# A change to a kernel

A Trainium2 kernel in raw Bass. Each change is traced through the code before it is run; then its result is given, and at the end why.

## The inputs

The reference program's inputs, by name, type and shape:

~~~text
x: float32 [6250, 128]
src: int32 [100000]
dst: int32 [100000]
edge_attr_128: float32 [100000, 128]
edge_attr_16: float32 [100000, 16]
edge_weight: float32 [100000]
L0_gnn_Wm1: float32 [306, 128]
L0_gnn_bm1: float32 [128]
L0_gnn_Wm2: float32 [128, 128]
L0_gnn_bm2: float32 [128]
L0_gnn_Wm3: float32 [128, 128]
L0_gnn_bm3: float32 [128]
L0_gnn_Wu1: float32 [256, 128]
L0_gnn_bu1: float32 [128]
L0_gnn_Wu2: float32 [128, 128]
L0_gnn_bu2: float32 [128]
L0_gnn_Wi1: float32 [128, 128]
L0_gnn_bi1: float32 [128]
L0_gnn_Wi2: float32 [128, 128]
L0_gnn_bi2: float32 [128]
L1_gnn_att_w: float32 [1, 384]
L1_gnn_att_b: float32 [1]
~~~

## The kernel

This version passes the check below. Parts that the changes do not touch are left out, as marked.

~~~python
N, E, H = 6250, 100000, 128
P = 128
NB = 49
NP = NB * P
ME = 512
M = 196
LASTB = E - ME
MASKED = (M * ME - E) // 4
TR = 6400
K = 4
RAD = 50
GRP = 4
W = 128
TOP = NP - W
NE, NGP, NOD = 6, 3, 6
FORCE = None
def edge0(m):
    return min(m * ME, LASTB)
class Plan:
    SEMS = {}
    def __init__(self, nc, ctx, prefix):
        self.nc, self.ctx, self.prefix = nc, ctx, prefix
        self.queues = {k: [] for k in ("pe", "act", "dve", "pool", "sp")}
        self.counts, self.owner = {}, {}
    def op(self, eng, fn, *waits, inc=None, n=1):
        if inc is not None:
            if inc not in self.counts:
                self.SEMS[self.prefix + inc] = self.ctx.enter_context(self.nc.semaphore(self.prefix + inc))
                self.counts[inc], self.owner[inc] = 0, eng
            assert self.owner[inc] == eng, inc
            self.counts[inc] += n
        self.queues[eng].append((fn, [w for w in waits if w is not None], inc, n))
        return self.at(inc) if inc is not None else None
    def at(self, inc):
        return (self.prefix + inc, self.counts[inc]) if inc in self.counts else None
    def run(self, eng, e, seen):
        for fn, waits, inc, n in self.queues[eng]:
            for name, value in waits:
                if seen.get(name, 0) < value:
                    e.wait_ge(self.SEMS[name], value)
                    seen[name] = value
            ins = fn()
            if inc is not None:
                ins.then_inc(self.SEMS[self.prefix + inc], n)
def gnn_kernel(nc, A, out):
# ... lines 46 to 49 left out
    ALU, ACT, AX = mybir.AluOpType, mybir.ActivationFunctionType, mybir.AxisListType
    V, S, T, G, SP = nc.vector, nc.scalar, nc.tensor, nc.gpsimd, nc.sync
    COEFF = -0.5 / (10.0 / 49.0) ** 2
    ctx = ExitStack()
    with ctx:
        pc = Plan(nc, ctx, "c_")
        op = pc.op
        def sb(name, shape, dt=f32):
            return ctx.enter_context(nc.sbuf_tensor(name, shape, dt))
        def dr(name, shape, dt=f32):
            return nc.dram_tensor(name, shape, dt, kind="Internal").ap()
        class Region:
            def __init__(self, name, size):
                self.t, self.size, self.off = sb(name, [P, size]), size, 0
            def take(self, shape, dt=f32):
                n = 1
                for k in shape:
                    n *= k
                words = n if dt != bf16 else n // 2
                assert self.off + words <= self.size
                v = self.t[:, self.off:self.off + words]
                self.off += words
                if dt != f32:
                    v = v.bitcast(dt)
                if len(shape) == 2:
                    v = v.rearrange("p (a b) -> p a b", a=shape[0])
                if len(shape) == 3:
                    v = v.rearrange("p (a b c) -> p a b c", a=shape[0], b=shape[1])
                return v
        banks = [ctx.enter_context(nc.psum_tensor(f"bank{i}", [P, 512], f32)) for i in range(8)]
# ... lines 80 to 82 left out
        acch, acce = ra.t[:, 0:NP], ra.t[:, NP:2 * NP]
        cst = sb("cst", [P, 264])
        ident, iota = cst[:, 0:128], cst[:, 128:256]
        thr, wcol, dummy, noff = (cst[:, 256 + i:257 + i] for i in range(4))
        identb = sb("identb", [P, P], bf16)
        iotab = sb("iotab", [P, P], bf16)
        onesb = sb("onesb", [P, P], bf16)
        zerob = sb("zerob", [P, 160], bf16)
        lo = {k: sb("lo_" + k, [P, 4, M]) for k in "sd"}
        hi = {k: sb("hi_" + k, [P, 4, M]) for k in "sd"}
# ... lines 93 to 95 left out
        ce = sb("ce", [P, 4, M])
        baser = sb("baser", [1, M + 1], i32)
        wm1a = sb("wm1a", [P, 2, H])
        wc = [sb(f"wc{i}", [P, H]) for i in range(2)]
        wm2 = sb("wm2", [P, H])
# ... lines 101 to 108 left out
        bm2r = sb("bm2r", [P, 4, H], bf16)
        attw = sb("attw", [P, 3, H])
        attb = sb("attb", [P, 1])
# ... lines 112 to 118 left out
        ring = Region("ring", 17000)
        ptab, qtab = dr("ptab", [NP, 3 * H], bf16), dr("qtab", [NP, 3 * H], bf16)
# ... lines 121 to 136 left out
        ring.off = 0
        def load(dst, src, eng="sp", name="ld"):
            e = {"sp": SP, "act": S}[eng]
            return op(eng, lambda: e.dma_start(dst, src), inc=f"{name}_{eng}", n=16)
# ... lines 141 to 174 left out
        wld, cld = pc.at("ld_sp"), pc.at("cst_act")
        def zero_tables(pl, k):
            for i in range(K):
                for j in range(5):
                    v = tabs[k][i].rearrange("(p r) c -> p (r c)", p=P)[:, j * 1280:(j + 1) * 1280]
                    z = pl.op("sp", lambda v=v: SP.dma_start(v, zerof), z0, inc="tz", n=16)
            return z
# ... lines 182 to 292 left out
        tabdone = [pc.at("pt0"), pc.at("pt1")]
# ... lines 294 to 296 left out
        op("pe", lambda: T.matmul(banks[7][:, 0:NB], zerob[:, 0:P], zerob[:, 0:NB], start=True, stop=False,
                                  skip_group_check=True), wready, inc="acc0")
        def tail_norm(pl, state):
            def dv(fn, *w):
                state["dv"] = pl.op("dve", fn, state.get("dv"), *w, inc="nd")
                return state["dv"]
            def ac(fn, *w):
                return pl.op("act", fn, *w, inc="na")
            def rstd(o):
                d = dv(lambda: V.tensor_scalar(o[:, :], mv[:, :, 1], 1e-5, None, ALU.add))
                a = ac(lambda: S.activation(o[:, :], o[:, :], ACT.Sqrt), d)
                return dv(lambda: V.reciprocal(o[:, :], o[:, :]), a)
            return dv, ac, rstd
# ... lines 310 to 334 left out
        def image_scale(dv, ac):
            d = dv(lambda: V.tensor_scalar(nb[1][:, :], nb[1][:, :], 1e-30, None, ALU.max))
            a = ac(lambda: S.activation(nb[2][:, :], nb[1][:, :], ACT.Sqrt), d)
            a = ac(lambda: S.activation(nb[4][:, :], nb[2][:, :], ACT.Tanh), a)
            dv(lambda: V.reciprocal(nb[5][:, :], nb[2][:, :]), a)
            dv(lambda: V.tensor_tensor(nb[5][:, :], nb[5][:, :], nb[4][:, :], ALU.mult))
            dv(lambda: V.tensor_scalar(nb[4][:, :], nb[4][:, :], 1e-15, None, ALU.max))
            dv(lambda: V.reciprocal(nb[4][:, :], nb[4][:, :]))
            dv(lambda: V.tensor_scalar(nb[4][:, :], nb[4][:, :], 0.996, 1.0, ALU.mult, ALU.min))
            dv(lambda: V.tensor_tensor(nb[5][:, :], nb[5][:, :], nb[4][:, :], ALU.mult))
        def radial_load(pl, g, wb, free):
            h = GRP // 2
            for half in range(2):
                for c in range(h):
                    e0 = edge0(g * GRP + half * h + c)
                    t = pl.op("sp", lambda half=half, c=c, e0=e0: SP.dma_start(
                        wb[64 * half:64 * half + 64, c, :],
                        A["edge_weight"][e0:e0 + ME].rearrange("(o e) -> o e", o=1).to_broadcast([64, ME])), free,
                        inc=f"wb{g % 2}", n=16)
            return t
        def radial(pl, wb, rd, loaded, free):
            a = pl.op("act", lambda: S.activation(wb, wb, ACT.Square, bias=noff), loaded, inc="rsq")
            return pl.op("act", lambda: S.activation(rd.rearrange("p c (s e) -> p c e s", s=4),
                                                     wb.rearrange("p c (e s) -> p c e s", s=4), ACT.Exp, scale=COEFF), a, free,
                         inc="rex")
        pf = Plan(nc, ctx, "f_")
        fo = pf.op
        rx.off = rt.off = ra.off = ring.off = 0
        gp = [rx.take([4, 3 * H], bf16) for _ in range(NGP)]
        rad = [rx.take([2, ME]) for _ in range(2)]
        wbc = [rx.take([2, ME]) for _ in range(2)]
        qw = [ring.take([3 * H], bf16) for _ in range(3)]
        ea = [ring.take([4, H]) for _ in range(NE)]
        prod = ring.take([4, H])
        ohd = [ring.take([4, W]) for _ in range(NOD)]
        ohl = [ring.take([4, P], bf16) for _ in range(2)]
        ohh = [ring.take([4, P], bf16) for _ in range(3)]
        ohtd = [ring.take([4, P], bf16) for _ in range(2)]
        ohts = [ring.take([8, P], bf16) for _ in range(2)]
        ohlf = [ring.take([4, P]) for _ in range(2)]
        sel = [ring.take([4, P]) for _ in range(2)]
        idf = ring.take([4])
        idx = [ring.take([4], i32) for _ in range(3)]
        mk = ring.take([4, 52])
        oha = [ring.take([4, NB]) for _ in range(2)]
        lg, at = [ring.take([4]) for _ in range(2)], [ring.take([4]) for _ in range(2)]
        bwin = [ring.take([4], bf16) for _ in range(3)]
        at0 = ring.off
        h1 = [ring.take([ME]) for _ in range(2)]
        val = [ring.take([4, H]) for _ in range(2)]
        ring.off = at0
        nu, nt_, nz, nr = [[ring.take([2, H]) for _ in range(2)] for _ in range(4)]
        assert ring.off == at0 + 2048
        rs = [ring.take([4, H]) for _ in range(3)]
        tch = [ra.t[:, i * 2048:(i + 1) * 2048].rearrange("p (k b f) -> p k b f", k=K, b=4) for i in range(3)]
        sup = xT.rearrange("p (b f) -> p b f", b=NB)
        TN = M + 4
        N5 = TN + 29
        PLAIN = N5 + 17 + 3 - M
        items = [("A", m) for m in range(M)] + [("B", m) for m in range(PLAIN)]
        late = 0
        for m in range(PLAIN, M):
            items.append(("BA", m))
            while late * (M - PLAIN) < PLAIN * (m - PLAIN + 1):
                items.append(("T", late))
                late += 1
        k = {}
        free = {}
        def base(e, m):
            return e.value_load(baser[0:1, m:m + 1], min_val=0, max_val=TOP)
        z = fo("pool", lambda: G.memset(ra.t[:, :], 0.0), tz, b3, *start, inc="zacc")
        for r in range(3):
            fo("dve", lambda r=r: V.memset(ohh[r], 0.0), *start, *tabdone, inc="zh")
            zh = pf.at("zh")
            k["ohh", r - 3] = fo("dve", lambda r=r: V.memset(ohh[r][:, :, NB:NB + 3], 1.0), zh, inc="zh")
        def prefetch(i):
            if i >= len(items) or items[i][0] == "T":
                return
            m = items[i][1]
            e0, v = edge0(m), ea[i % NE]
            k["ea", i] = fo("sp", lambda: SP.dma_start(
                v, A["edge_attr_128"][e0:e0 + ME, :].rearrange("(p s) f -> p s f", s=4)), *tabdone,
                *k.get(("eafree", i - NE), ()), inc=f"ea{i % NE}", n=16)
        def gather(i):
            if i >= len(items) or items[i][0] != "A":
                return
            m, v = items[i][1], gp[i % NGP]
            for s in range(4):
                k["gp", i] = fo("pool", lambda s=s: G.indirect_dma_start(
                    out=v[:, s, :], out_offset=None, in_=ptab[:, :],
                    in_offset=bass.IndirectOffsetOnAxis(ap=gis[:, s, m:m + 1], axis=0)),
                    cols, *tabdone, pc.at("xt"), k.get(("h1p", i - NGP)), inc=f"gp{i % NGP}", n=16)
        def s0(i):
            kind, m = items[i]
            src = "d" if kind == "A" else "s"
            if kind == "A":
                v = ea[i % NE]
                k["dot"] = fo("dve", lambda: V.tensor_tensor(prod, v, attw[:, 2:3, :].to_broadcast([P, 4, H]), ALU.mult),
                              k["ea", i], k.get("ce"), inc="dot")
                k["eafree", i] = [k["dot"]]
                q = qw[i % 3]
                k["qw", i] = fo("sp", lambda: SP.dma_start(q, qtab[bass.ds(base(SP, m), W), :]), *tabdone,
                                k.get(("h1p", i - 3)), inc=f"qw{i % 3}", n=16)
            elif kind in ("BA", "T"):
                q = bwin[i % 3]
                k["bw", i] = fo("sp", lambda: SP.dma_start(q, btab[bass.ds(base(SP, m), W), :]), k["btab"],
                                k.get(("gat", i - 3)), inc=f"bw{i % 3}", n=16)
            o, l, h = ohd[i % NOD], ohl[i % 2], ohh[i % 3]
            for s in range(4):
                k["od", i] = fo("dve", lambda s=s: V.tensor_scalar(o[:, s, :], iota, rel[:, s, m:m + 1], None, ALU.is_equal),
                                k.get(("odfree", i - NOD)), *start, inc="od")
            for s in range(4):
                fo("dve", lambda s=s: V.tensor_scalar(l[:, s, :], iotab[:, :], lo[src][:, s, m:m + 1], None, ALU.is_equal),
                   *k.get(("olfree", i - 2), ()), inc="ol")
            for s in range(4):
                k["oh", i] = fo("dve", lambda s=s: V.tensor_scalar(h[:, s, 0:NB], iotab[:, 0:NB], hi[src][:, s, m:m + 1], None,
                                                                   ALU.is_equal), k.get(("ohh", i - 3)),
                                *k.get(("ohhfree", i - 3), ()), inc="ol")
            if kind == "A":
                k["ce"] = fo("dve", lambda: V.tensor_reduce(ce[:, :, m], prod, AX.X, ALU.add), k["dot"], inc="ce")
        def s1(i):
            kind, m = items[i]
            o, l, h = ohd[i % NOD], ohl[i % 2], ohh[i % 3]
            if kind != "A":
                bk = banks[1][:, :].bitcast(bf16).rearrange("p (a e) -> p a e", a=8)
                n = 4 if kind == "T" else 8
                for s in range(n):
                    w = l[:, s, :] if s < 4 else h[:, s - 4, :]
                    p = fo("pe", lambda s=s, w=w: T.transpose(bk[:, s, :], w, identb[:, :]), k["oh", i], free.get(1), inc="ots")
                ot = ohts[i % 2]
                free[1] = k["ots", i] = fo("act", lambda: S.copy(ot[:, 0:n, :], bk[:, 0:n, :]), p, k.get(("otsfree", i - 2)),
                                           inc="otsc")
            if kind != "B":
                for s in range(4):
                    p2 = fo("pe", lambda s=s: T.transpose(banks[3][:, s * P:(s + 1) * P], o[:, s, :], ident), k["od", i],
                            free.get(3), inc="otd")
                k["odfree", i] = p2
                od = ohtd[i % 2]
                free[3] = k["otd", i] = fo("act", lambda: S.copy(od.rearrange("p s e -> p (s e)"), banks[3][:, :]), p2,
                                           k.get(("otdfree", i - 2)), inc="otdc")
            if kind != "T":
                bank, c0_ = (banks[7], 0) if kind == "A" else (banks[0], 0)
                for s in range(4):
                    p = fo("pe", lambda s=s: T.matmul(bank[:, c0_:c0_ + NB], l[:, s, :], h[:, s, 0:NB], start=False, stop=False,
                                                      skip_group_check=True), k["oh", i], inc="cnt")
            k["olfree", i] = [p]
            k["ohhfree", i] = [p]
            if kind in ("BA", "T"):
                f = ohlf[i % 2]
                k["olf", i] = fo("act", lambda: S.copy(f, l), k["oh", i], k.get(("smm", i - 2)), inc="olf")
                k["olfree", i] = [p, k["olf", i]]
        def s2(i):
            kind, m = items[i]
            if kind == "A":
                g, od, q, hh = gp[i % NGP], ohtd[i % 2], qw[i % 3], h1[i % 2]
                half, c = divmod(m % GRP, GRP // 2)
                rd = rad[(m // GRP) % 2]
                fo("pe", lambda: T.matmul(banks[1][:, :], wc[half][:, :], rd[:, c, :], start=True, stop=False,
                                          skip_group_check=True), k["rad", m // GRP], free.get(1), inc="h1p")
                for u in range(3):
                    k["otdfree", i] = fo("pe", lambda u=u: T.matmul(
                        banks[1][:, :], q[:, u * H:(u + 1) * H], od.rearrange("p s e -> p (s e)"), start=False, stop=False,
                        skip_group_check=True), k["otd", i], k["qw", i], inc="h1p")
                for s in range(4):
                    for u in range(3):
                        p = fo("pe", lambda s=s, u=u: T.matmul(banks[1][:, s * P:(s + 1) * P], g[:, s, u * H:(u + 1) * H],
                                                               identb[:, :], start=False, stop=(u == 2),
                                                               skip_group_check=True), k["gp", i], inc="h1p")
                k["h1p", i] = k["radused", m // GRP] = p
                free[1] = k["h1", i] = fo("act", lambda: S.activation(hh, banks[1][:, :], ACT.Silu), p, k.get(("h2p", i - 2)),
                                          inc="h1")
                return
            ot, od, h = ohts[i % 2], ohtd[i % 2], ohh[i % 3]
            if kind != "T":
                sl = sel[i % 2]
                for s in range(4):
                    for u in range(2):
                        p = fo("pe", lambda s=s, u=u: T.matmul(
                            banks[2][:, s * P:(s + 1) * P], ot[:, 4 * u + s, :], ot[:, 4 * u + s, :],
                            start=(s == 0 and u == 0), stop=(u == 1), skip_group_check=True), k["ots", i], free.get(2),
                            inc="selp")
                k["otsfree", i] = p
                free[2] = k["sel", i] = fo("act", lambda: S.activation(sl.rearrange("p s e -> p (s e)"), banks[2][:, :],
                                                                       ACT.Relu, bias=neg4[:, :]), p, k.get(("rp", i - 2)),
                                           neg4z, inc="sel")
            if kind != "B":
                bw = bwin[i % 3]
                for s in range(4):
                    for u in range(3):
                        fo("pe", lambda s=s, u=u: T.matmul(banks[7][:, s * 52:s * 52 + NB], ot[:, s, :], abp[:, 0, u, :],
                                                           start=(s == 0 and u == 0), stop=(u == 2), skip_group_check=True),
                           k["ots", i], k["abp"], free.get(7), inc="gat")
                for s in range(4):
                    p = fo("pe", lambda s=s: T.matmul(banks[7][:, s * 52 + NB:s * 52 + 52], od[:, s, :], bw[:, 0:3],
                                                      start=False, stop=True, skip_group_check=True), k["otd", i], k["bw", i],
                           inc="gat")
                k["otsfree", i] = k["otdfree", i] = k["gat", i] = p
                lgi, ati, oi = lg[i % 2], at[i % 2], oha[i % 2]
                free[7] = d = fo("dve", lambda: V.tensor_tensor(mk, banks[7][:, 0:208].rearrange("p (s b) -> p s b", s=4),
                                                                h[:, :, 0:52], ALU.mult), p, k.get("mkr"), inc="mk")
                k["mkr"] = d = fo("dve", lambda: V.tensor_reduce(lgi, mk, AX.X, ALU.add), d, k.get(("at", i - 2)), inc="mk")
                d = fo("dve", lambda: V.tensor_tensor(lgi, lgi, ce[:, :, m], ALU.add), d, inc="mk")
                k["at", i] = a = fo("act", lambda: S.activation(ati, lgi, ACT.Sigmoid, bias=attb[:, :]), d,
                                    k.get(("oha", i - 2)), inc="at")
                k["atdve", i] = a
        def s2b(i):
            if items[i][0] not in ("BA", "T"):
                return
            ati, oi, h = at[i % 2], oha[i % 2], ohh[i % 3]
            k["oha", i] = fo("dve", lambda: V.tensor_tensor(
                oi, h[:, :, 0:NB], ati.rearrange("p (s o) -> p s o", o=1).to_broadcast([P, 4, NB]), ALU.mult), k["at", i],
                k.get(("smm", i - 2)), inc="oha")
            k["ohhfree", i] = k.get(("ohhfree", i), []) + [k["oha", i]]
        def s3(i):
            kind, m = items[i]
            if kind == "A":
                hh, v = h1[i % 2], val[i % 2]
                fo("pe", lambda: T.matmul(banks[2][:, :], onesb[:, :], bm2r[:, :, :].rearrange("p s f -> p (s f)"), start=True,
                                          stop=False, skip_group_check=True), free.get(2), inc="h2p")
                for s in range(4):
                    p = fo("pe", lambda s=s: T.matmul(banks[2][:, s * P:(s + 1) * P], hh[:, s * P:(s + 1) * P], wm2[:, :],
                                                      start=False, stop=True, skip_group_check=True), k["h1", i], inc="h2p")
                k["h2p", i] = p
                free[2] = k["h2", i] = fo("act", lambda: S.activation(v.rearrange("p s f -> p (s f)"), banks[2][:, :], ACT.Silu),
                                          p, k.get(("w", i - 2)), inc="h2")
                return
            if kind != "B":
                f, oi = ohlf[i % 2], oha[i % 2]
                for s in range(4):
                    k["smm", i] = k["sdone"] = fo("pe", lambda s=s: T.matmul(
                        banks[0][:, 98:147], f[:, s, :], oi[:, s, :], start=False, stop=False, skip_group_check=True),
                        k["olf", i], k["oha", i], inc="smm")
            if kind == "T":
                return
            v, o, sl, r, ix = ea[i % NE], ohd[i % NOD], sel[i % 2], rs[state["nsc"] % 3], idx[state["nsc"] % 3]
            j = state["nsc"]
            state["nsc"] += 1
            for s in range(4):
                fo("pe", lambda s=s: T.matmul(banks[4][:, 0:W], v[:, s, :], o[:, s, :], start=(s == 0), stop=(s == 3),
                                              skip_group_check=True), k["ea", i], k["od", i], *free.get(4, ()), inc="rp")
            for s in range(4):
                fo("pe", lambda s=s: T.matmul(banks[4][:, 128 + s:129 + s], sl[:, s, :], wcol, start=False, stop=True,
                                              skip_group_check=True), k["sel", i], inc="rp")
            p1 = pf.at("rp")
            for s in range(4):
                p = fo("pe", lambda s=s: T.matmul(banks[5][:, s * P:(s + 1) * P], sl[:, s, :], v[:, s, :], start=(s == 0),
                                                  stop=True, skip_group_check=True), free.get(5), inc="rp")
            k["rp", i] = k["odfree", i] = p
            k["eafree", i] = [p]
            gone = [k.get(("sc", j - 3, s)) for s in range(4)]
            free[5] = a = fo("act", lambda: S.copy(r.rearrange("p s f -> p (s f)"), banks[5][:, :]), p, *gone, k.get("wlast"),
                             inc="rs")
            k["idf"] = d = fo("dve", lambda: V.scalar_tensor_tensor(out=idf, in0=banks[4][:, 128:132], scalar=thr,
                                                                    in1=mds[:, :, m], op0=ALU.is_lt, op1=ALU.mult), p1,
                              k.get("idx"), inc="idf")
            k["idx"] = x = fo("dve", lambda: V.tensor_scalar(ix, idf, dummy, None, ALU.add), d, *gone, inc="idx")
            def add():
                w = acce[:, bass.ds(base(V, m), W)]
                return V.tensor_tensor(w, w, banks[4][:, 0:W], ALU.add)
            k["acce"] = e = fo("dve", add, p1, z, k.get("acce"), inc="acce")
            free[4] = [d, e]
            for s in range(4):
                tb = tabs["s"][s]
                k["sc", j, s] = fo("pool", lambda s=s, tb=tb: G.indirect_dma_start(
                    out=tb[:, :], out_offset=bass.IndirectOffsetOnAxis(ap=ix[:, s:s + 1], axis=0), in_=r[:, s, :],
                    in_offset=None, compute_op=ALU.add), a, x, tz, k.get(("sc", j - 1, s)), inc=f"sc{s}", n=16)
        def s4(i):
            kind, m = items[i]
            if kind != "A":
                return
            v, o = val[i % 2], ohd[i % NOD]
            for s in range(4):
                p = fo("pe", lambda s=s: T.matmul(banks[4][:, 0:W], v[:, s, :], o[:, s, :], start=(s == 0), stop=(s == 3)),
                       k["h2", i], *free.get(4, ()), inc="w")
            k["w", i] = k["wlast"] = k["odfree", i] = p
            def add():
                w = acch[:, bass.ds(base(V, m), W)]
                return V.tensor_tensor(w, w, banks[4][:, 0:W], ALU.add)
            k["acch"] = d = fo("dve", add, p, z, k.get("acch"), inc="acch")
            free[4] = [d]
        pairs = [list(range(2 * j, min(2 * j + 2, NB))) for j in range(25)]
        def n0(j):
            bl = pairs[j]
            for u, b in enumerate(bl):
                fo("pe", lambda u=u, b=b: T.matmul(banks[3][:, u * P:(u + 1) * P], xT[:, b * P:(b + 1) * P], wu1[:, 0, :],
                                                   start=(u == 0), stop=False, skip_group_check=True), free.get(3), k["acch"],
                   inc="n0")
                fo("pe", lambda u=u: T.matmul(banks[3][:, u * P:(u + 1) * P], onesb[:, :], bias3[:, 2, :], start=False,
                                              stop=False, skip_group_check=True), inc="n0")
                p = fo("pe", lambda u=u, b=b: T.matmul(banks[3][:, u * P:(u + 1) * P], acch[:, b * P:(b + 1) * P], w31[:, :],
                                                       start=False, stop=True, skip_group_check=True), inc="n0")
            t = nz[j % 2]
            for u, b in enumerate(bl):
                d = fo("dve", lambda u=u, b=b: V.scalar_tensor_tensor(
                    out=t[:, u, :], in0=vbc[:, :], scalar=acc[:, 1, b:b + 1], in1=banks[3][:, u * P:(u + 1) * P], op0=ALU.mult,
                    op1=ALU.add), p, k["cntd"], k.get(("nu", j - 2)), k["wlast"], inc="nz")
            free[3] = d
            o, n = nu[j % 2], len(bl)
            k["nu", j] = fo("act", lambda: S.activation(o[:, 0:n, :], t[:, 0:n, :], ACT.Silu), d, k.get(("n1", j - 2)),
                            inc="nu")
        def n1(j):
            bl, o, t = pairs[j], nu[j % 2], nt_[j % 2]
            for u in range(len(bl)):
                p = fo("pe", lambda u=u: T.transpose(banks[6][:, u * P:(u + 1) * P], o[:, u, :], ident), k["nu", j],
                       free.get(6), inc="n1")
            k["n1", j] = p
            n = len(bl)
            free[6] = k["nt", j] = fo("dve", lambda: V.tensor_copy(t[:, 0:n, :], banks[6][:, 0:n * P].rearrange(
                "p (u f) -> p u f", u=n)), p, k.get(("n2", j - 2)), inc="nt")
        def n2(j):
            n, t, r = len(pairs[j]), nt_[j % 2], nr[j % 2]
            k["n2", j] = p = fo("pe", lambda: T.matmul(banks[7][:, 0:n * P], w21[:, :], t[:, 0:n, :], start=True, stop=True),
                                k["nt", j], free.get(7), inc="n2")
            free[7] = k["nr", j] = fo("act", lambda: S.activation(r[:, 0:n, :], banks[7][:, 0:n * P].rearrange(
                "p (u f) -> p u f", u=n), ACT.Silu, bias=b21[:, :]), p, k.get(("n3", j - 2)), inc="nr")
# ... lines 650 to 667 left out
        def n5(b):
            d = fdv(lambda: V.tensor_scalar(x_sb[:, b, :], x_sb[:, b, :], mv[:, b, 0:1], nb[0][:, b:b + 1], ALU.subtract,
                                            ALU.mult))
            fdv(lambda: V.tensor_tensor_reduce(out=junk, in0=x_sb[:, b, :], in1=x_sb[:, b, :], scale=1.0, scalar=0.0,
                                               op0=ALU.mult, op1=ALU.add, accum_out=nb[1][:, b:b + 1]))
            for j in range(2):
                fdv(lambda j=j: V.tensor_tensor_reduce(out=junk, in0=x_sb[:, b, :], in1=attw[:, j, :], scale=1.0, scalar=0.0,
                                                       op0=ALU.mult, op1=ALU.add, accum_out=ab[j][:, b:b + 1]))
        def nodes(t):
            if t == TN:
                k["cntd"] = fo("dve", lambda: V.tensor_copy(acc[:, 1, :], banks[7][:, 0:NB]), pf.at("cnt"), inc="cntd")
                free[7] = k["cntd"]
                for b0 in range(0, full, 12):
                    fo("sp", lambda b0=b0: SP.dma_start(x_sb[:, b0:b0 + 12, :], A["x"][b0 * P:(b0 + 12) * P, :].rearrange(
                        "(b p) f -> p b f", p=P)), k["h1p", M - 1], k["rad", M // GRP - 1], inc="x", n=16)
                zz = fo("dve", lambda: V.memset(x_sb[96:128, full, :], 0.0), k["h1p", M - 1], k["rad", M // GRP - 1],
                        inc="cntd")
                k["x"] = fo("sp", lambda: SP.dma_start(x_sb[0:N - full * P, full, :], A["x"][full * P:N, :]), zz, inc="x",
                            n=16)
            for c, f in ((3, n3), (2, n2), (1, n1), (0, n0)):
                if 0 <= t - TN - c < 25:
                    f(t - TN - c)
            if t == N5 - 1:
                frstd(nb[0])
            if N5 <= t < N5 + 17:
                for b in range(3 * (t - N5), min(3 * (t - N5) + 3, NB)):
                    n5(b)
            if t == N5 + 17:
                log_scale(fdv, fac)
                d = k["abp"] = fdv(lambda: V.tensor_copy(bt[:, :, 0:3], abp[:, 1, :, :].rearrange("p k b -> p b k")))
                k["btab"] = fo("sp", lambda: SP.dma_start(btab.rearrange("(b p) c -> p b c", p=P), bt[:, :, :]), d, inc="bt",
                               n=16)
        def radials(t):
            g, r = divmod(t + 6, GRP)
            if r == 0 and 0 <= g < M // GRP:
                k["wb", g] = radial_load(pf, g, wbc[g % 2], k.get(("rad", g - 2)) or pc.at("xt"))
            g, r = divmod(t + 2, GRP)
            if r == 0 and 0 <= g < M // GRP:
                k["rad", g] = radial(pf, wbc[g % 2], rad[g % 2], k["wb", g], k.get(("radused", g - 2)))
        st6, junk = sb("st6", [P, 2, 6]), prod[:, 0, :]
        neg4 = sb("neg4", [P, 1])
        neg4z = fo("dve", lambda: V.memset(neg4[:, :], -4.0), inc="neg4")
        ni = len(items)
        for t in range(-6, ni + 5):
            for c, f in ((4, s4), (3, s3), (2, s2), (1, s1)):
                if 0 <= t - c < ni:
                    f(t - c)
            if 0 <= t < ni:
                s0(t)
            if 0 <= t - 2 < ni:
                s2b(t - 2)
            nodes(t)
            radials(t)
            if t + 2 >= 0:
                prefetch(t + 2)
            if t + 1 >= 0:
                gather(t + 1)
        dv, ac, rstd = fdv, fac, frstd
        state["dv"] = pf.at("acce")
        dv(lambda: V.tensor_copy(acc[:, 0, :], banks[0][:, 0:NB]), pf.at("cnt"), pf.at("smm"), k.get("idx"), k.get("mkr"))
        dv(lambda: V.tensor_scalar(rcnt[:, :, :], acc[:, 0:2, :], 1.0, None, ALU.max))
        dv(lambda: V.reciprocal(rcnt[:, :, :], rcnt[:, :, :]))
        dv(lambda: V.tensor_scalar(acc[:, 2, :], banks[0][:, 98:147], 1.0, None, ALU.add))
        dv(lambda: V.tensor_tensor(nb[3][:, :], nb[3][:, :], acc[:, 2, :], ALU.mult))
        ready = state["dv"]
        sq = None
        sdone = [k["sc", M - 1, s] for s in range(4)]
        for q in range(13):
            n = min(4, NB - 4 * q)
            tc_ = tch[q % 3]
            for i in range(K):
                tt = fo("sp", lambda i=i, q=q, n=n, tc_=tc_: SP.dma_start(
                    tc_[:, i, 0:n, :], tabs["s"][i][4 * q * P:(4 * q + n) * P, :].rearrange("(b p) f -> p b f", p=P)),
                    *sdone, ready, k.get(("tc", q - 3)), inc=f"tc{q % 3}", n=16)
            bk, bd = banks[1 + q % 2], banks[5 + q % 2]
            for u in range(n):
                p2 = fo("pe", lambda u=u, q=q, bd=bd: T.transpose(bd[:, u * P:(u + 1) * P], acce[:, (4 * q + u) * P:
# ... lines 745 to 800 left out
        def body(name, e):
            seen = {}
            pc.run(name, e, seen)
            e.wait_ge(Plan.SEMS[flag[0]], flag[1])
            ok = e.value_load(baser[0:1, M:M + 1], min_val=0, max_val=1)
            with e.If(ok == 1):
                pf.run(name, e, dict(seen))
            with e.Else():
                pg.run(name, e, dict(seen))
        @block.sync
        def _(e):
            body("sp", e)
        @block.gpsimd
        def _(e):
            body("pool", e)
        @block.scalar
        def _(e):
            body("act", e)
        @block.vector
        def _(e):
            body("dve", e)
        @block.tensor
        def _(e):
            body("pe", e)
_INS = ['x', 'src', 'dst', 'edge_attr_128', 'edge_weight', 'L0_gnn_Wm1', 'L0_gnn_bm1', 'L0_gnn_Wm2', 'L0_gnn_bm2',
# ... lines 826 to 840 left out
def kernel(**inputs):
# ... lines 842 to 847 left out
    for name in _INS + ["consts"]:
        a = consts() if name == "consts" else _np.ascontiguousarray(inputs[name])
        arrays[f"in_{name}"] = a
        args[name] = nc.dram_tensor(f"in_{name}", a.shape, _mybir.dt.from_np(a.dtype), kind="ExternalInput").ap()
    out = nc.dram_tensor("out_0", (6250, 128), _mybir.dt.float32, kind="ExternalOutput").ap()
# ... lines 853 to 856 left out
~~~

## The check

Each version is built for the chip and then run in the instruction-level simulator with its race detector on. The run must end, and the outputs must be finite and agree with the reference within bounds. A version can fail by a data race, a semaphore race, a deadlock, NaN or inf, wrong values, a read of memory that it has not written, or a refusal by the build. The simulator fills memory that was never written with NaN and refuses most reads of bytes that still belong to an earlier tile.

## Change 1, to the kernel above

~~~diff
--- before.py
+++ after.py
@@ -12,7 +12,7 @@
 GRP = 4
 W = 128
 TOP = NP - W
-NE, NGP, NOD = 6, 3, 6
+NE, NGP, NOD = 5, 3, 6
 FORCE = None
 def edge0(m):
     return min(m * ME, LASTB)
@@ -352,8 +352,9 @@
                         A["edge_weight"][e0:e0 + ME].rearrange("(o e) -> o e", o=1).to_broadcast([64, ME])), free,
                         inc=f"wb{g % 2}", n=16)
             return t
-        def radial(pl, wb, rd, loaded, free):
-            a = pl.op("act", lambda: S.activation(wb, wb, ACT.Square, bias=noff), loaded, inc="rsq")
+        def radial_square(pl, wb, loaded):
+            return pl.op("act", lambda: S.activation(wb, wb, ACT.Square, bias=noff), loaded, inc="rsq")
+        def radial(pl, wb, rd, a, free):
             return pl.op("act", lambda: S.activation(rd.rearrange("p c (s e) -> p c e s", s=4),
                                                      wb.rearrange("p c (e s) -> p c e s", s=4), ACT.Exp, scale=COEFF), a, free,
                          inc="rex")
@@ -367,9 +368,9 @@
         ea = [ring.take([4, H]) for _ in range(NE)]
         prod = ring.take([4, H])
         ohd = [ring.take([4, W]) for _ in range(NOD)]
-        ohl = [ring.take([4, P], bf16) for _ in range(2)]
-        ohh = [ring.take([4, P], bf16) for _ in range(3)]
-        ohtd = [ring.take([4, P], bf16) for _ in range(2)]
+        ohl = [ring.take([4, P], bf16) for _ in range(4)]
+        ohh = [ring.take([4, P], bf16) for _ in range(4)]
+        ohtd = [ring.take([4, P], bf16) for _ in range(3)]
         ohts = [ring.take([8, P], bf16) for _ in range(2)]
         ohlf = [ring.take([4, P]) for _ in range(2)]
         sel = [ring.take([4, P]) for _ in range(2)]
@@ -388,7 +389,7 @@
         rs = [ring.take([4, H]) for _ in range(3)]
         tch = [ra.t[:, i * 2048:(i + 1) * 2048].rearrange("p (k b f) -> p k b f", k=K, b=4) for i in range(3)]
         sup = xT.rearrange("p (b f) -> p b f", b=NB)
-        TN = M + 4
+        TN = M + 6
         N5 = TN + 29
         PLAIN = N5 + 17 + 3 - M
         items = [("A", m) for m in range(M)] + [("B", m) for m in range(PLAIN)]
@@ -403,10 +404,10 @@
         def base(e, m):
             return e.value_load(baser[0:1, m:m + 1], min_val=0, max_val=TOP)
         z = fo("pool", lambda: G.memset(ra.t[:, :], 0.0), tz, b3, *start, inc="zacc")
-        for r in range(3):
+        for r in range(4):
             fo("dve", lambda r=r: V.memset(ohh[r], 0.0), *start, *tabdone, inc="zh")
             zh = pf.at("zh")
-            k["ohh", r - 3] = fo("dve", lambda r=r: V.memset(ohh[r][:, :, NB:NB + 3], 1.0), zh, inc="zh")
+            k["ohh", r - 4] = fo("dve", lambda r=r: V.memset(ohh[r][:, :, NB:NB + 3], 1.0), zh, inc="zh")
         def prefetch(i):
             if i >= len(items) or items[i][0] == "T":
                 return
@@ -418,7 +419,9 @@
         def gather(i):
             if i >= len(items) or items[i][0] != "A":
                 return
-            m, v = items[i][1], gp[i % NGP]
+            m, v, q = items[i][1], gp[i % NGP], qw[i % 3]
+            k["qw", i] = fo("sp", lambda: SP.dma_start(q, qtab[bass.ds(base(SP, m), W), :]), *tabdone,
+                            k.get(("h1p", i - 3)), inc=f"qw{i % 3}", n=16)
             for s in range(4):
                 k["gp", i] = fo("pool", lambda s=s: G.indirect_dma_start(
                     out=v[:, s, :], out_offset=None, in_=ptab[:, :],
@@ -432,29 +435,26 @@
                 k["dot"] = fo("dve", lambda: V.tensor_tensor(prod, v, attw[:, 2:3, :].to_broadcast([P, 4, H]), ALU.mult),
                               k["ea", i], k.get("ce"), inc="dot")
                 k["eafree", i] = [k["dot"]]
-                q = qw[i % 3]
-                k["qw", i] = fo("sp", lambda: SP.dma_start(q, qtab[bass.ds(base(SP, m), W), :]), *tabdone,
-                                k.get(("h1p", i - 3)), inc=f"qw{i % 3}", n=16)
             elif kind in ("BA", "T"):
                 q = bwin[i % 3]
                 k["bw", i] = fo("sp", lambda: SP.dma_start(q, btab[bass.ds(base(SP, m), W), :]), k["btab"],
                                 k.get(("gat", i - 3)), inc=f"bw{i % 3}", n=16)
-            o, l, h = ohd[i % NOD], ohl[i % 2], ohh[i % 3]
+            o, l, h = ohd[i % NOD], ohl[i % 4], ohh[i % 4]
+            for s in range(4):
+                fo("dve", lambda s=s: V.tensor_scalar(l[:, s, :], iotab[:, :], lo[src][:, s, m:m + 1], None, ALU.is_equal),
+                   *k.get(("olfree", i - 4), ()), inc="ol")
+            for s in range(4):
+                k["oh", i] = fo("dve", lambda s=s: V.tensor_scalar(h[:, s, 0:NB], iotab[:, 0:NB], hi[src][:, s, m:m + 1], None,
+                                                                   ALU.is_equal), k.get(("ohh", i - 4)),
+                                *k.get(("ohhfree", i - 4), ()), inc="ol")
             for s in range(4):
                 k["od", i] = fo("dve", lambda s=s: V.tensor_scalar(o[:, s, :], iota, rel[:, s, m:m + 1], None, ALU.is_equal),
                                 k.get(("odfree", i - NOD)), *start, inc="od")
-            for s in range(4):
-                fo("dve", lambda s=s: V.tensor_scalar(l[:, s, :], iotab[:, :], lo[src][:, s, m:m + 1], None, ALU.is_equal),
-                   *k.get(("olfree", i - 2), ()), inc="ol")
-            for s in range(4):
-                k["oh", i] = fo("dve", lambda s=s: V.tensor_scalar(h[:, s, 0:NB], iotab[:, 0:NB], hi[src][:, s, m:m + 1], None,
-                                                                   ALU.is_equal), k.get(("ohh", i - 3)),
-                                *k.get(("ohhfree", i - 3), ()), inc="ol")
             if kind == "A":
                 k["ce"] = fo("dve", lambda: V.tensor_reduce(ce[:, :, m], prod, AX.X, ALU.add), k["dot"], inc="ce")
         def s1(i):
             kind, m = items[i]
-            o, l, h = ohd[i % NOD], ohl[i % 2], ohh[i % 3]
+            o, l, h = ohd[i % NOD], ohl[i % 4], ohh[i % 4]
             if kind != "A":
                 bk = banks[1][:, :].bitcast(bf16).rearrange("p (a e) -> p a e", a=8)
                 n = 4 if kind == "T" else 8
@@ -469,9 +469,9 @@
                     p2 = fo("pe", lambda s=s: T.transpose(banks[3][:, s * P:(s + 1) * P], o[:, s, :], ident), k["od", i],
                             free.get(3), inc="otd")
                 k["odfree", i] = p2
-                od = ohtd[i % 2]
+                od = ohtd[i % 3]
                 free[3] = k["otd", i] = fo("act", lambda: S.copy(od.rearrange("p s e -> p (s e)"), banks[3][:, :]), p2,
-                                           k.get(("otdfree", i - 2)), inc="otdc")
+                                           k.get(("otdfree", i - 3)), inc="otdc")
             if kind != "T":
                 bank, c0_ = (banks[7], 0) if kind == "A" else (banks[0], 0)
                 for s in range(4):
@@ -479,32 +479,35 @@
                                                       skip_group_check=True), k["oh", i], inc="cnt")
             k["olfree", i] = [p]
             k["ohhfree", i] = [p]
-            if kind in ("BA", "T"):
-                f = ohlf[i % 2]
+        def s3c(i):
+            if items[i][0] in ("BA", "T"):
+                f, l = ohlf[i % 2], ohl[i % 4]
                 k["olf", i] = fo("act", lambda: S.copy(f, l), k["oh", i], k.get(("smm", i - 2)), inc="olf")
-                k["olfree", i] = [p, k["olf", i]]
+                k["olfree", i] = k["olfree", i] + [k["olf", i]]
         def s2(i):
             kind, m = items[i]
             if kind == "A":
-                g, od, q, hh = gp[i % NGP], ohtd[i % 2], qw[i % 3], h1[i % 2]
+                g, od, q, hh = gp[i % NGP], ohtd[i % 3], qw[i % 3], h1[i % 2]
+                bi = (1, 5)[i % 2]
+                bk = banks[bi]
                 half, c = divmod(m % GRP, GRP // 2)
                 rd = rad[(m // GRP) % 2]
-                fo("pe", lambda: T.matmul(banks[1][:, :], wc[half][:, :], rd[:, c, :], start=True, stop=False,
-                                          skip_group_check=True), k["rad", m // GRP], free.get(1), inc="h1p")
+                fo("pe", lambda: T.matmul(bk[:, :], wc[half][:, :], rd[:, c, :], start=True, stop=False,
+                                          skip_group_check=True), k["rad", m // GRP], free.get(bi), inc="h1p")
                 for u in range(3):
                     k["otdfree", i] = fo("pe", lambda u=u: T.matmul(
-                        banks[1][:, :], q[:, u * H:(u + 1) * H], od.rearrange("p s e -> p (s e)"), start=False, stop=False,
+                        bk[:, :], q[:, u * H:(u + 1) * H], od.rearrange("p s e -> p (s e)"), start=False, stop=False,
                         skip_group_check=True), k["otd", i], k["qw", i], inc="h1p")
                 for s in range(4):
                     for u in range(3):
-                        p = fo("pe", lambda s=s, u=u: T.matmul(banks[1][:, s * P:(s + 1) * P], g[:, s, u * H:(u + 1) * H],
+                        p = fo("pe", lambda s=s, u=u: T.matmul(bk[:, s * P:(s + 1) * P], g[:, s, u * H:(u + 1) * H],
                                                                identb[:, :], start=False, stop=(u == 2),
                                                                skip_group_check=True), k["gp", i], inc="h1p")
                 k["h1p", i] = k["radused", m // GRP] = p
-                free[1] = k["h1", i] = fo("act", lambda: S.activation(hh, banks[1][:, :], ACT.Silu), p, k.get(("h2p", i - 2)),
+                free[bi] = k["h1", i] = fo("act", lambda: S.activation(hh, bk[:, :], ACT.Silu), p, k.get(("h2p", i - 2)),
                                           inc="h1")
                 return
-            ot, od, h = ohts[i % 2], ohtd[i % 2], ohh[i % 3]
+            ot, od, h = ohts[i % 2], ohtd[i % 3], ohh[i % 4]
             if kind != "T":
                 sl = sel[i % 2]
                 for s in range(4):
@@ -529,18 +532,17 @@
                                                       start=False, stop=True, skip_group_check=True), k["otd", i], k["bw", i],
                            inc="gat")
                 k["otsfree", i] = k["otdfree", i] = k["gat", i] = p
-                lgi, ati, oi = lg[i % 2], at[i % 2], oha[i % 2]
+                lgi = lg[i % 2]
                 free[7] = d = fo("dve", lambda: V.tensor_tensor(mk, banks[7][:, 0:208].rearrange("p (s b) -> p s b", s=4),
                                                                 h[:, :, 0:52], ALU.mult), p, k.get("mkr"), inc="mk")
                 k["mkr"] = d = fo("dve", lambda: V.tensor_reduce(lgi, mk, AX.X, ALU.add), d, k.get(("at", i - 2)), inc="mk")
-                d = fo("dve", lambda: V.tensor_tensor(lgi, lgi, ce[:, :, m], ALU.add), d, inc="mk")
-                k["at", i] = a = fo("act", lambda: S.activation(ati, lgi, ACT.Sigmoid, bias=attb[:, :]), d,
-                                    k.get(("oha", i - 2)), inc="at")
-                k["atdve", i] = a
+                k["lg", i] = fo("dve", lambda: V.tensor_tensor(lgi, lgi, ce[:, :, m], ALU.add), d, inc="mk")
         def s2b(i):
             if items[i][0] not in ("BA", "T"):
                 return
-            ati, oi, h = at[i % 2], oha[i % 2], ohh[i % 3]
+            lgi, ati, oi, h = lg[i % 2], at[i % 2], oha[i % 2], ohh[i % 4]
+            k["at", i] = fo("act", lambda: S.activation(ati, lgi, ACT.Sigmoid, bias=attb[:, :]), k["lg", i],
+                            k.get(("oha", i - 2)), inc="at")
             k["oha", i] = fo("dve", lambda: V.tensor_tensor(
                 oi, h[:, :, 0:NB], ati.rearrange("p (s o) -> p s o", o=1).to_broadcast([P, 4, NB]), ALU.mult), k["at", i],
                 k.get(("smm", i - 2)), inc="oha")
@@ -548,22 +550,17 @@
         def s3(i):
             kind, m = items[i]
             if kind == "A":
-                hh, v = h1[i % 2], val[i % 2]
-                fo("pe", lambda: T.matmul(banks[2][:, :], onesb[:, :], bm2r[:, :, :].rearrange("p s f -> p (s f)"), start=True,
-                                          stop=False, skip_group_check=True), free.get(2), inc="h2p")
+                hh, v, bi = h1[i % 2], val[i % 2], (2, 6)[i % 2]
+                bk = banks[bi]
+                fo("pe", lambda: T.matmul(bk[:, :], onesb[:, :], bm2r[:, :, :].rearrange("p s f -> p (s f)"), start=True,
+                                          stop=False, skip_group_check=True), free.get(bi), inc="h2p")
                 for s in range(4):
-                    p = fo("pe", lambda s=s: T.matmul(banks[2][:, s * P:(s + 1) * P], hh[:, s * P:(s + 1) * P], wm2[:, :],
+                    p = fo("pe", lambda s=s: T.matmul(bk[:, s * P:(s + 1) * P], hh[:, s * P:(s + 1) * P], wm2[:, :],
                                                       start=False, stop=True, skip_group_check=True), k["h1", i], inc="h2p")
                 k["h2p", i] = p
-                free[2] = k["h2", i] = fo("act", lambda: S.activation(v.rearrange("p s f -> p (s f)"), banks[2][:, :], ACT.Silu),
+                free[bi] = k["h2", i] = fo("act", lambda: S.activation(v.rearrange("p s f -> p (s f)"), bk[:, :], ACT.Silu),
                                           p, k.get(("w", i - 2)), inc="h2")
                 return
-            if kind != "B":
-                f, oi = ohlf[i % 2], oha[i % 2]
-                for s in range(4):
-                    k["smm", i] = k["sdone"] = fo("pe", lambda s=s: T.matmul(
-                        banks[0][:, 98:147], f[:, s, :], oi[:, s, :], start=False, stop=False, skip_group_check=True),
-                        k["olf", i], k["oha", i], inc="smm")
             if kind == "T":
                 return
             v, o, sl, r, ix = ea[i % NE], ohd[i % NOD], sel[i % 2], rs[state["nsc"] % 3], idx[state["nsc"] % 3]
@@ -582,8 +579,7 @@
             k["rp", i] = k["odfree", i] = p
             k["eafree", i] = [p]
             gone = [k.get(("sc", j - 3, s)) for s in range(4)]
-            free[5] = a = fo("act", lambda: S.copy(r.rearrange("p s f -> p (s f)"), banks[5][:, :]), p, *gone, k.get("wlast"),
-                             inc="rs")
+            free[5] = a = fo("act", lambda: S.copy(r.rearrange("p s f -> p (s f)"), banks[5][:, :]), p, *gone, inc="rs")
             k["idf"] = d = fo("dve", lambda: V.scalar_tensor_tensor(out=idf, in0=banks[4][:, 128:132], scalar=thr,
                                                                     in1=mds[:, :, m], op0=ALU.is_lt, op1=ALU.mult), p1,
                               k.get("idx"), inc="idf")
@@ -607,11 +603,22 @@
                 p = fo("pe", lambda s=s: T.matmul(banks[4][:, 0:W], v[:, s, :], o[:, s, :], start=(s == 0), stop=(s == 3)),
                        k["h2", i], *free.get(4, ()), inc="w")
             k["w", i] = k["wlast"] = k["odfree", i] = p
+        def s4b(i):
+            m = items[i][1]
+            if items[i][0] != "A":
+                return
             def add():
                 w = acch[:, bass.ds(base(V, m), W)]
                 return V.tensor_tensor(w, w, banks[4][:, 0:W], ALU.add)
-            k["acch"] = d = fo("dve", add, p, z, k.get("acch"), inc="acch")
+            k["acch"] = d = fo("dve", add, k["w", i], z, k.get("acch"), inc="acch")
             free[4] = [d]
+        def s4s(i):
+            if items[i][0] in ("BA", "T"):
+                f, oi = ohlf[i % 2], oha[i % 2]
+                for s in range(4):
+                    k["smm", i] = k["sdone"] = fo("pe", lambda s=s: T.matmul(
+                        banks[0][:, 98:147], f[:, s, :], oi[:, s, :], start=False, stop=False, skip_group_check=True),
+                        k["olf", i], k["oha", i], inc="smm")
         pairs = [list(range(2 * j, min(2 * j + 2, NB))) for j in range(25)]
         def n0(j):
             bl = pairs[j]
@@ -703,25 +710,27 @@
                 k["wb", g] = radial_load(pf, g, wbc[g % 2], k.get(("rad", g - 2)) or pc.at("xt"))
             g, r = divmod(t + 2, GRP)
             if r == 0 and 0 <= g < M // GRP:
-                k["rad", g] = radial(pf, wbc[g % 2], rad[g % 2], k["wb", g], k.get(("radused", g - 2)))
+                k["rsq", g] = radial_square(pf, wbc[g % 2], k["wb", g])
+            g, r = divmod(t + 1, GRP)
+            if r == 0 and 0 <= g < M // GRP:
+                k["rad", g] = radial(pf, wbc[g % 2], rad[g % 2], k["rsq", g], k.get(("radused", g - 2)))
         st6, junk = sb("st6", [P, 2, 6]), prod[:, 0, :]
         neg4 = sb("neg4", [P, 1])
         neg4z = fo("dve", lambda: V.memset(neg4[:, :], -4.0), inc="neg4")
         ni = len(items)
-        for t in range(-6, ni + 5):
-            for c, f in ((4, s4), (3, s3), (2, s2), (1, s1)):
-                if 0 <= t - c < ni:
+        ATT, ROW, ALL = ("BA", "T"), ("B", "BA"), ("A", "B", "BA", "T")
+        STAGES = ((6, ("A",), s4), (4, ATT, s4s), (0, ALL, s0), (6, ("A",), s4b), (3, ROW, s3), (5, ("A",), s3), (3, ATT, s2b),
+                  (3, ("A",), s2), (2, ("B", "BA", "T"), s2), (1, ALL, s1), (3, ATT, s3c))
+        for t in range(-6, ni + 7):
+            for c, kinds, f in STAGES:
+                if 0 <= t - c < ni and items[t - c][0] in kinds:
                     f(t - c)
-            if 0 <= t < ni:
-                s0(t)
-            if 0 <= t - 2 < ni:
-                s2b(t - 2)
             nodes(t)
             radials(t)
-            if t + 2 >= 0:
-                prefetch(t + 2)
             if t + 1 >= 0:
-                gather(t + 1)
+                prefetch(t + 1)
+            if t >= 0:
+                gather(t)
         dv, ac, rstd = fdv, fac, frstd
         state["dv"] = pf.at("acce")
         dv(lambda: V.tensor_copy(acc[:, 0, :], banks[0][:, 0:NB]), pf.at("cnt"), pf.at("smm"), k.get("idx"), k.get("mkr"))
~~~

### Trace

**1. Hunks in order.**
- `NE` goes from 6 to 5.
- `radial` is split into `radial_square` and `radial`.
- Rings grow: `ohl` 2 to 4, `ohh` 3 to 4, `ohtd` 2 to 3. `TN` becomes M+6.
- `zh` presets four `ohh` slots.
- The `qw` load moves from `s0` to `gather`. `s0` now writes `ohl` and `ohh` before `ohd`.
- The `ohlf` copy moves to `s3c`, and the Sigmoid moves to `s2b` through `k["lg", i]`.
- `s2` A alternates banks 1/5, and `s3` A alternates banks 2/6.
- `smm` moves to `s4s`, and the `acch` add to `s4b`. The `rs` copy loses its `wlast` wait.
- Radial timing changes, a `STAGES` table drives the loop, and prefetch and gather run one trip later.

**2. Space in `ring` (17000 words).** qw 576, ea 2560, prod 512, ohd 3072, ohl 1024, ohh 1024, ohtd 768, ohts 1024, ohlf 1024 and sel 1024 make 12608. Then idf 4, idx 12, mk 208, oha 392, lg and at 16, and bwin 6 give at0 = 13246. Adding 2048 gives 15294, and rs 1536 gives 16830. That is 170 words below the limit, so the assertion in `take` holds. The region itself does not grow.

**3. Could a wait cycle arise?** Each wait is a value already returned by `fo` or `pf.at`, so it names an operation queued earlier in Python order. Queues keep that order, so no cycle can form. The danger is instead a `k.get` that returns None, or a hard lookup made too early.

**4. First trips.** At t=-1, `prefetch(0)` sets `k["ea",0]`, and `s0(0)` at t=0 reads it. `gather(0)` at t=0 sets `qw` and `gp`. `s1(0)` is at t=1, and `s2(0)` at t=3 needs `k["rad",0]`, set at t=-1. The square is at t=-2 and the load at t=-6. `s3(0)` is at t=5, `s4(0)` and `s4b(0)` at t=6. Every hard lookup is satisfied.

**5. Rings for A items, at i=100.**
- `gather(100)` at t=100 waits for `h1p(97)`. `s2(97)` has c=3, so it ran in that same trip, before gather. `gp` and `qw` are both covered.
- `ohd`: `s0(100)` waits for `odfree(94)`. `s4(94)` runs at t=100 and comes before `s0` in STAGES, so the value is the `w` matmul and not the earlier transpose.
- `ohtd`: `s1(100)` at t=101 waits for `otdfree(97)`, set at t=100.
- `h1`: `s2(100)` at t=103 waits for `h2p(98)`. `s3(98)` at t=103 precedes it in STAGES.
- `val`: `s3(100)` at t=105 waits for `w(98)` from t=104.
- `rad`: group g is written at t=4g-1, and its wait `radused(g-2)` is final after m=4g-5, at t=4g-2. `wbc` for g reloads after `rad(g-2)`, the last reader, at t=4g-9.

**6. One-hot slots.** For BA and T, `ohl(i)` is read at i+1 by PE and at i+3 by `s3c`, which extends `olfree`. `s0(i+4)` waits on the extended list. `ohh(i)` is read by PE, by `mk` at i+2 and by `oha` at i+3. `oha` follows `mk` through `lg` and `at`, and `ohhfree` includes it before `s0(i+4)`. The ones in columns 49:52 are set for r=0..3 under keys -4..-1, which items 0..3 look up. Later trips write only 0:NB.

**7. `ea` with five slots.** A row item loads at t=i-1 and is read in `s3` at i+3. Slot reuse comes at t=i+4 and waits for `eafree(i)`. What if item i-5 is a T? It has no `eafree`, so the load of i carries no direct wait, and the last reader is `rp(i-10)`.

PLAIN = 231+20-196 = 55, so there are 141 BA to 55 T: BA T BA BA T BA BA BA T, with no two T adjacent. When i-5 is T, i-6 is BA. Prefetch i-1 has then made SP wait on `rp(i-6)`. If i-1 is also T, prefetch i-2 or i-3 waited on i-7 or i-8. Each is a later value of the monotone `rp` semaphore, so `rp(i-10)` is covered.

**8. Attention chain for item i.** `lg` is written at i+2 after `at(i-2)`, which was queued at i+1. `at` is written at i+3 after `oha(i-2)`. `oha` and `ohlf` are written at i+3 after `smm(i-2)`, queued at i+2. `s4s` reads them at i+4 with `olf` and `oha` as waits. The last item runs at ni+3, inside `ni + 7`, and the tail waits on `pf.at("smm")`.

`sel(i)` with i-2 a T gets None. ACT, however, had already waited on `rp(i-4)` for its `rs` copy at t=i-1.

**9. PSUM at the A/B handover.**
- t=197: `s2(194)` uses bank 1, then `s1(196)` transposes into bank 1 after `free[1]`=h1(194).
- t=198: `s2(195)` uses bank 5, and `s2(196)` uses bank 2 after h2(192).
- t=199: `s4(193)` writes bank 4, `s4b` sets `free[4]`, and then `s3(196)` waits on it. `s3(196)` takes bank 5 after `free[5]`=h1(195). `s3(194)` takes bank 2 after sel(196).
- t=200: `s3(195)` takes bank 6. `n1` first uses bank 6 at t=203 and waits for `free[6]`=h2(195).

Between `s4` and `s4b` nothing else writes bank 4. Each new bank group opens with a start that clears the whole bank, and later slices overwrite where bits are clear, which agrees with the Trainium skill's PSUM page on `first_mm`.

**10. First use of banks 5 and 6.** `free` is empty there. Could prologue readers remain? PE reaches item 1's `s2` only after item 0 waited for `gp(0)`, which follows `cols`, `tabdone` and `xt`, and for `od`, which follows `start`. The prologue's bank users are in left-out lines. Nothing printed shows an unordered one.

**11. Removed `wlast` wait on `rs`.** `rs` begins at at0+2048, beyond `h1` and `val`. Bank 5 is ordered by `p`, and old `rs` contents by `gone`. The wait protected nothing visible. The node buffers over `h1`/`val` still wait: `nz` names `wlast`, and `nu`, `nt`, `nr` follow it.

**12. Node phase.** TN=202 follows `s4b(195)` at t=201, so `k["acch"]` is final. The x loads name `h1p(195)` and `rad(48)`, both queued (t=198, t=191). `btab` is queued at t=248, and the first BA is item 251, so its lookup succeeds. That BA's `ohtd` write has no `otdfree(248)`, but ACT waited for `h1p(195)` before its Silu.

**13. Other users of `radial`.** Its fourth argument is now the squared tile's token. Whether the fallback plan `pg` calls it is in left-out lines. A call there would skip the square only in the branch taken when `ok` is not 1. This stays a residual doubt.

**14. Weighing.** No fault was found on the printed path. The riskiest new access is bank 5 shared by odd A items and the `rp` matmuls; `free.get(5)` and `free.get(bi)` close it. Next is the `ea` slot behind a T item, closed by the monotone `rp` waits on SP. The remaining risk lies in the unseen prologue, `n3` and the fallback. The forecast is that the version passes.

Verdict before the run: it passes the check (chance of passing: 86 in 100).

### Result

The version passed the check.

## Why change 1 passed

A near version failed with a data race:

~~~text
RaceCondition: Single-core race (core 0)
WRITE(ring) without proper synchronization with prior op WRITE(ring) that updates f_qw0 to 16, but this WRITE only waited on f_qw0 >= 0. Both are SDMA packets (numbered per (queue, engine) ring, over the whole run, in the order their producers registered them): prior is packets on HWDGE queue of SP (qSPDynamicHW) engines 0,1,2,3,4,5,6,7,8,9,10,11,12,13,14,15 (#106 on engine 0); current is packets on HWDGE queue of SP (qSPDynamicHW) engines 0,1,2,3,4,5,6,7,8,9,10,11,12,13,14,15 (#116 on engine 0): same ring (engine 0), but no packet from #106 up to (not including) #116 carries DMB or WB, and a  [cut]
[cut]
~~~

From that version to this one:

~~~diff
--- before.py
+++ after.py
@@ -420,5 +420,7 @@
             if i >= len(items) or items[i][0] != "A":
                 return
-            m, v = items[i][1], gp[i % NGP]
+            m, v, q = items[i][1], gp[i % NGP], qw[i % 3]
+            k["qw", i] = fo("sp", lambda: SP.dma_start(q, qtab[bass.ds(base(SP, m), W), :]), *tabdone,
+                            k.get(("h1p", i - 3)), inc=f"qw{i % 3}", n=16)
             for s in range(4):
                 k["gp", i] = fo("pool", lambda s=s: G.indirect_dma_start(
@@ -434,7 +436,4 @@
                               k["ea", i], k.get("ce"), inc="dot")
                 k["eafree", i] = [k["dot"]]
-                q = qw[i % 3]
-                k["qw", i] = fo("sp", lambda: SP.dma_start(q, qtab[bass.ds(base(SP, m), W), :]), *tabdone,
-                                k.get(("h1p", i - 3)), inc=f"qw{i % 3}", n=16)
             elif kind in ("BA", "T"):
                 q = bwin[i % 3]
~~~

The fragile place is the refill of `qw[i % 3]`. Its only protection against the slot's previous use is `k.get(("h1p", i - 3))`, and `get` silently returns None if that key is not yet recorded.

In `STAGES`, A-kind `s2` has offset 3, so `s2(i-3)` records `h1p` in trip t=i, but the `s0` entry comes earlier in that trip. `gather(t)` is called after the whole `STAGES` loop. The passing version issues the load there, so the lookup finds the token. That token also orders the two loads, because the `h1p` matmuls themselves wait on `k["qw", i-3]`.

The near version left the load in `s0`. At t=3, `s0(3)` looks up `h1p(0)` before `s2(0)` has run, gets None and refills slot 0 with no wait on its earlier use. The message fits: the prior WRITE brings `f_qw0` to 16, which is item 0's load, and the current one, likely item 3's, waited only on `f_qw0 >= 0`.

The deciding rule, that a plan wait exists only if its key was stored earlier in Python order, comes from the code. The Trainium skill's DMA page adds that two DMAs on one queue are not ordered without a completion wait. The near version would risk overwriting `q` under the PE's reads on a chip (not run).

The trace in hindsight. The forecast was right. Step 5 decided it: `s2(97)` has c=3 and runs at t=100 before `gather(100)`, so `h1p(97)` is already stored. It gave this one line and did not say that `s0` stands before `s2` in `STAGES`, which is why the move was needed. Steps 10 and 13 rested on left-out lines: the pass clears the prologue's use of banks 5 and 6 in the simulator for the tested input, but does not show that the branch with `pg`, the open doubt about `radial`, was run.

To carry over. When a pipelined emitter's stages are reordered or given new offsets, check for each `k.get((name, i - n))` that the stage storing that key runs earlier in Python order, within the same trip as well; a missing key drops the wait silently.
